# A change to a kernel

A Trainium2 kernel in raw Bass. Each change is traced through the code before it is run; then its result is given, and at the end why.

## The kernel

This version passes the check below. Parts that the changes do not touch are left out, as marked.

~~~python
import numpy as np
import concourse.bass as bass
# ... lines 3 to 8 stand in the diff
AX = mybir.AxisListType.X
P = 128
D = 128
J = 8
# ... lines 13 to 23 stand in the diff
RT = ((6, 17), (6,))
def program(nc, x, src, dst, ea, eps, We, be, W1, b1, bn_g, bn_b, bn_rm, bn_rv, W2, b2, ln_g, ln_b,
            Wm, Wself, out):
    N = x.shape[0]
    E = src.shape[0]
    G = -(-E // GE)
    PAIRS = G // 2
    assert G == 2 * PAIRS and N % (2 * CN) == 0
    DUP = G * GE - E
    CPAIRS = N // (2 * CN)
# ... lines 34 to 40 stand in the diff
        def sb(name, shape, dt=F32):
            return ctx.enter_context(nc.sbuf_tensor(name, shape, dt))
        def ps(name, shape):
            return ctx.enter_context(nc.psum_tensor(name, shape, F32))
        def sem(name):
            return ctx.enter_context(nc.semaphore(name))
        acc = sb("acc", [P, NPAD])
        iota = sb("iota", [P, NPAD])
        ident = sb("ident", [P, P])
# ... lines 50 to 62 left out
        rows = sb("rows", [P, 3, D])
        be_row = sb("be_row", [1, 3, D])
# ... lines 65 to 77 stand in the diff
        vmax = sb("vmax", [P, J])
        vmin = sb("vmin", [P, J])
        viol = sb("viol", [P, 4])
# ... lines 81 to 91 stand in the diff
        psM2 = ps("psM", [P, J, D])
# ... lines 93 to 99 stand in the diff
        s_wT = sem("s_wT")
        s_be = sem("s_be")
# ... lines 102 to 113 left out
        s_hot = sem("s_hot")
        s_seg = sem("s_seg")
        s_acc = sem("s_acc")
        s_chk = sem("s_chk")
        s_chkp = sem("s_chkp")
        s_flag = sem("s_flag")
# ... lines 120 to 126 left out
        g_z = [sem(f"g_z{l}") for l in range(2)]
        g_df = [sem(f"g_df{l}") for l in range(2)]
# ... lines 129 to 141 stand in the diff
        n_h1 = sem("n_h1")
        n_a1 = sem("n_a1")
        n_h2 = [sem(f"n_h2{l}") for l in range(2)]
        n_ch = [sem(f"n_ch{l}") for l in range(2)]
        n_sq = [sem(f"n_sq{l}") for l in range(2)]
        n_aT = sem("n_aT")
# ... lines 148 to 156 stand in the diff
        psN_node = psN[:, 0:TC, 0:NT]
        psM_node = psM2[0:NT, 0:TC, :]
        block = ctx.enter_context(nc.Block())
        def later(value):
            return not isinstance(value, int) or value > 0
        def edges(t, off):
            return t[bass.ds(off, GE)].rearrange("(p j) -> p j", j=J)
        def attrs(off):
            return ea[bass.ds(off, GE), :].rearrange("(p j) d -> p (j d)", j=J)
        def group_offset(i, b, last):
            return E - GE if last and b == 1 else i * (2 * GE) + b * GE
        def node_rows(t, c):
            return t[bass.ds(c * CN, CN), :].rearrange("(t p) d -> p t d", p=NT)
# ... lines 170 to 175 stand in the diff
            sp.dma_start(Ws_sb[:, :], Wself).then_inc(s_const, 16)
            for k, v in enumerate((b1, bn_g, bn_b, bn_rm, bn_rv)):
                sp.dma_start(cols[:, k:k + 1], v.rearrange("(p o) -> p o", o=1)).then_inc(s_const, 16)
            sp.dma_start(cols[:, 5:6], eps.rearrange("(a o) -> a o", o=1).broadcast_to([P, 1])).then_inc(s_const, 16)
            for k, v in enumerate((b2, ln_g, ln_b)):
                sp.dma_start(rows[:, k, :], v.rearrange("(o d) -> o d", o=1).broadcast_to([P, D])).then_inc(s_const, 16)
            sp.dma_start(be_row[:, 0, :], be.rearrange("(o d) -> o d", o=1)).then_inc(s_const, 16)
            sp.wait_ge(s_prep, 5)
            for k in range(3):
                sp.dma_start(be3[k:k + 1, :], be_part[0:1, k, :]).then_inc(s_be, 16)
            def load(i, b, last):
                off = group_offset(i, b, last)
# ... lines 188 to 195 stand in the diff
                    sp.wait_ge(s_tr[b], H * i)
                sp.dma_start(ea_sb[b][:, :, :].rearrange("p j d -> p (j d)"), attrs(off)).then_inc(s_ea[b], 16)
            for b in range(2):
                load(0, b, False)
            with sp.Fori(1, PAIRS - 1) as i:
                for b in range(2):
                    load(i, b, False)
            for b in range(2):
                load(PAIRS - 1, b, True)
            def general_loads(l, sp_off, g):
                if later(g * NW):
                    sp.wait_ge(g_acc[l], g * NW)
                sp.dma_start(srci[0][:, :], edges(src, sp_off)).then_inc(g_in[l], 16)
                sp.dma_start(dsti[0][:, :], edges(dst, sp_off)).then_inc(g_in[l], 16)
# ... lines 210 to 217 stand in the diff
                        general_loads(l, g * GE, g)
                    general_loads(l, E - GE, G - 1)
            general(0)
            def nodes(l, source, target):
                sp.wait_ge(s_done[l], 1)
                def step(i):
                    for b in range(2):
                        c = i * 2 + b
                        if later(16 * i):
                            sp.wait_ge(n_out[l][b], 16 * i)
                        sp.dma_start(xc[b][:, :, :], node_rows(source, c)).then_inc(n_x[l][b], 16)
                    for b in range(2):
                        c = i * 2 + b
                        sp.wait_ge(n_ch[l], c * CH[l] + CH[l])
                        sp.dma_start(node_rows(target, c), oc[b][:, :, :]).then_inc(n_out[l][b], 16)
                step(0)
                with sp.Fori(1, CPAIRS) as i:
                    step(i)
# ... lines 236 to 257 stand in the diff
        def _(pool):
# ... lines 259 to 270 stand in the diff
                for j in range(J):
                    pool.indirect_dma_start(rows_[:, j, :], None, table,
                                            bass.IndirectOffsetOnAxis(ap=idx[:, j:j + 1], axis=0)).then_inc(signal, 16)
            def group(i, b):
                pool.wait_ge(s_ix[b], 16 * i + 16)
                if later(H * i):
                    pool.wait_ge(s_pre[b], H * i)
                gather(x[:, :], srci[b], xg[b], s_xg[b])
            for b in range(2):
                group(0, b)
            with pool.Fori(1, PAIRS) as i:
# ... lines 282 to 289 stand in the diff
                        if later(g * NW):
                            pool.wait_ge(g_acc[l], g * NW)
                        gather(table, srci[0], xg[0], g_xg[l])
                    group(0)
# ... lines 294 to 327 stand in the diff
                for b in range(2):
                    group(i, b)
            act.wait_ge(s_flag, 1)
            v = act.value_load(flag[0:1, 0:1], min_val=0, max_val=1)
            with act.If(v == 1):
                def general_group(g):
                    for h in range(H):
                        act.wait_ge(g_tr, g * H + (h + 1))
# ... lines 336 to 346 left out
            def step(c):
# ... lines 348 to 352 left out
                for k in range(2):
                    act.wait_ge(n_ch[0], c * CH[0] + SQ[0][k])
                    nc.scalar.activation(z[:, 1, :, :], z[:, 0, :, :], ACT.Square).then_inc(n_sq[0], 1)
                    act.wait_ge(n_ch[0], c * CH[0] + RT[0][k])
                    nc.scalar.activation(st[:, 4, :], st[:, 3, :], ACT.Sqrt).then_inc(n_sq[0], 1)
# ... lines 358 to 363 stand in the diff
                    act.wait_ge(n_h2[1], c)
                nc.scalar.copy(aT[:, :, :], psN_node).then_inc(n_aT, 1)
                act.wait_ge(n_ch[1], c * CH[1] + SQ[1][0])
                nc.scalar.activation(z[:, 1, :, :], z[:, 0, :, :], ACT.Square).then_inc(n_sq[1], 1)
                act.wait_ge(n_ch[1], c * CH[1] + RT[1][0])
                nc.scalar.activation(st[:, 4, :], st[:, 3, :], ACT.Sqrt).then_inc(n_sq[1], 1)
            step(0)
            with act.Fori(1, 2 * CPAIRS) as c:
# ... lines 372 to 378 stand in the diff
            n = [0]
            def prep(ins):
                n[0] += 1
                ins.then_inc(s_prep, 1)
# ... lines 383 to 388 left out
            prep(nc.vector.tensor_scalar(one_eps[:, :], cols[:, 5:6], 1.0, None, ALU.add))
            prep(nc.vector.tensor_scalar(bn_t[:, 0:1], cols[:, 4:5], EPS, None, ALU.add))
            dve.wait_ge(s_bn, 1)
            prep(nc.vector.reciprocal(bn_t[:, 2:3], bn_t[:, 1:2]))
            prep(nc.vector.tensor_mul(bn_scale[:, :], bn_t[:, 2:3], cols[:, 1:2]))
# ... lines 394 to 405 stand in the diff
                return dve.value_load(idx[0:1, 0:1], min_val=0, max_val=N - 1)
            def masked(where, signal):
                nc.vector.tensor_mul(relm[:, 0, :], where, keep[:, :]).then_inc(signal, 1)
                dve.wait_ge(signal, 1)
# ... lines 410 to 415 stand in the diff
                base = base_of(dsti[b])
                if later(g):
                    dve.wait_ge(s_hot, g)
                nc.vector.tensor_scalar(rel[:, :], dsti[b][:, :], iota[:, bass.ds(base, 1)], None,
                                        ALU.subtract).then_inc(s_rel, 1)
                dve.wait_ge(s_rel, g * 3 + 1)
# ... lines 422 to 432 stand in the diff
                for h in range(H):
# ... lines 434 to 444 stand in the diff
                for b in range(2):
# ... lines 446 to 451 stand in the diff
                ins.then_inc(s_chk, 1)
                dve.wait_ge(s_chk, k[0])
            chk(nc.vector.tensor_reduce(viol[:, 0:1], vmax[:, :], axis=AX, op=ALU.max))
            chk(nc.vector.tensor_reduce(viol[:, 1:2], vmin[:, :], axis=AX, op=ALU.min))
# ... lines 456 to 462 stand in the diff
                dve.wait_ge(g_in[l], g * (48 - 16 * l) + (48 - 16 * l))
                if later(g * NW):
                    dve.wait_ge(g_acc[l], g * NW)
                nc.vector.tensor_copy(dstf[:, 0, :], dsti[0][:, :]).then_inc(g_df[l], 1)
                dve.wait_ge(g_df[l], g + 1)
                where = masked(dstf[:, 0, :], g_mask[l]) if last else dstf[:, 0, :]
                if l == 0:
                    dve.wait_ge(g_xg[l], g * (16 * J) + 16 * J)
                    if later(g * H):
                        dve.wait_ge(g_msg, g * H)
                    for h in range(H):
                        dve.wait_ge(g_mm, g * H + (h + 1))
                        nc.vector.tensor_add(pre[h][:, :, :], psM[h][:, :, :],
                                             xg[0][:, h * JH:(h + 1) * JH, :]).then_inc(g_pre, 1)
                dve.sem_inc(s_through, 1)
                with dve.Fori(0, NW) as w:
                    nc.vector.tensor_tensor(whot[:, :, :], where.unsqueeze(2).broadcast_to([P, J, WW]),
                                            iota[:, bass.ds(w * WW, WW)].unsqueeze(1).broadcast_to([P, J, WW]),
                                            ALU.is_equal).then_inc(g_hot[l], 1)
                    dve.wait_ge(g_seg[l], g * NW + w + 1)
                    nc.vector.tensor_add(acc[:, bass.ds(w * WW, WW)], acc[:, bass.ds(w * WW, WW)],
# ... lines 484 to 491 stand in the diff
                    general_group(l, 0, False)
                    with dve.Fori(1, G - 1) as g:
                        general_group(l, g, False)
                    general_group(l, G - 1, True)
                    dve.wait_ge(g_acc[l], G * NW)
# ... lines 497 to 502 stand in the diff
                    k[0] += 1
                    ins.then_inc(n_ch[l], 1)
                    dve.wait_ge(n_ch[l], c * CH[l] + k[0])
# ... lines 506 to 509 left out
            def norm(l, c, link, slot, which, result):
                link(nc.vector.tensor_reduce(st[:, 0, :], z[:, slot, :, :], axis=AX, op=ALU.add))
                link(nc.vector.tensor_scalar(st[:, 1, :], st[:, 0, :], 1.0 / D, None, ALU.mult))
                at = link(nc.vector.tensor_sub(z[:, 0, :, :], z[:, slot, :, :], per_row(1)))
# ... lines 514 to 516 left out
                at = link(nc.vector.tensor_scalar(st[:, 3, :], st[:, 2, :], 1.0 / D, EPS, ALU.mult, ALU.add))
# ... lines 518 to 523 left out
            def step(i):
                for b in range(2):
# ... lines 526 to 535 left out
                    if later(c * CH[0]):
                        dve.wait_ge(n_ch[0], c * CH[0])
# ... lines 538 to 542 left out
                    link(nc.vector.scalar_tensor_tensor(out=z[:, 3, :, :], in0=z[:, 2, :, :], scalar=0.0,
# ... lines 544 to 583 stand in the diff
                for b in range(2):
# ... lines 585 to 588 left out
                    nc.vector.tensor_copy(hT[:, :, :], acc[:, bass.ds(c * CN, CN)].rearrange(
                        "d (t n) -> d t n", t=TC)).then_inc(n_hT[1], 1)
                    dve.wait_ge(n_h2[1], c + 1)
                    if later(c * CH[1]):
                        dve.wait_ge(n_ch[1], c * CH[1])
# ... lines 594 to 596 left out
                    norm(1, c, link, 2, 0, oc[b][:, :, :])
            step(0)
            with dve.Fori(1, CPAIRS) as i:
                step(i)
# ... lines 601 to 612 stand in the diff
                        ins = nc.tensor.transpose(psT[h][:, j, :], ea_sb[b][:, h * JH + j, :], ident[:, :])
                    ins.then_inc(signal, 1)
            def project(h, signal):
                nc.tensor.matmul(psM[h][:, :, :], ones3[:, :], be3[:, :].unsqueeze(1).broadcast_to([3, JH, D]),
                                 start=True, stop=False)
                for j in range(JH):
                    ins = nc.tensor.matmul(psM[h][:, j, :], eaT[h][:, j, :], WeT[:, :], start=False,
                                           stop=j == JH - 1)
                ins.then_inc(signal, 1)
            def group(i, b):
                g = i * 2 + b
                pe.wait_ge(s_ea[b], 32 * i + 32)
# ... lines 625 to 635 stand in the diff
                for h in range(H):
                    pe.wait_ge(s_msg, g * 2 + (h + 1))
                    for j in range(JH):
                        ins = nc.tensor.matmul(psA[0][:, 0:W], msg[h][:, j, :], hot[:, h * JH + j, :],
                                               start=h + j == 0, stop=h * JH + j == J - 1)
                ins.then_inc(s_seg, 1)
            for b in range(2):
                group(0, b)
# ... lines 644 to 654 stand in the diff
                            pe.wait_ge(g_in[l], g * 48 + 48)
                            if later(g * H):
                                pe.wait_ge(g_eaT, g * H)
                            transpose_group(0, g_tr)
                            if later(g * H):
                                pe.wait_ge(g_pre, g * H)
                            for h in range(H):
                                pe.wait_ge(g_eaT, g * H + (h + 1))
# ... lines 663 to 667 left out
                        with pe.Fori(0, NW) as w:
                            pe.wait_ge(g_hot[l], g * NW + w + 1)
                            for j in range(J):
                                rows_ = msg[j // JH][:, j % JH, :] if l == 0 else xg[0][:, j, :]
                                ins = nc.tensor.matmul(psA[0][:, :], rows_, whot[:, j, :], start=j == 0,
# ... lines 673 to 678 left out
            def step(i):
                for b in range(2):
# ... lines 681 to 684 left out
                    for t in range(TC):
                        ins = nc.tensor.transpose(psN[:, t, 0:NT], xc[b][:, t, :], ident[0:NT, 0:NT])
# ... lines 687 to 690 left out
                    for t in range(TC):
                        ins = nc.tensor.matmul(psT2[:, t, 0:NT], W1T[:, :], hT[:, t, :], start=True, stop=True)
                    ins.then_inc(n_h1, 1)
                    pe.wait_ge(n_a1, c + 1)
                    if later(c * CH[0]):
                        pe.wait_ge(n_ch[0], c * CH[0])
                    for t in range(TC):
                        ins = nc.tensor.matmul(psM2[0:NT, t, :], aT[:, t, :], W2T[:, :], start=True, stop=True)
                    ins.then_inc(n_h2[0], 1)
# ... lines 700 to 720 stand in the diff
                    c = i * 2 + b
# ... lines 722 to 724 left out
                    for t in range(TC):
                        ins = nc.tensor.transpose(psN[:, t, 0:NT], xc[b][:, t, :], ident[0:NT, 0:NT])
                    ins.then_inc(n_xT[1], 1)
# ... lines 728 to 731 left out
                    for t in range(TC):
                        nc.tensor.matmul(psM2[0:NT, t, :], hT[:, t, :], Wm_sb[:, :], start=True, stop=False)
                        ins = nc.tensor.matmul(psM2[0:NT, t, :], aT[:, t, :], Ws_sb[:, :], start=False, stop=True)
# ... lines 735 to 757 left out
~~~

## The check

Each version is built for the chip and then run in the instruction-level simulator with its race detector on. The run must end, and the outputs must be finite and agree with the reference within bounds. A version can fail by a data race, a semaphore race, a deadlock, NaN or inf, wrong values, a read of memory that it has not written, or a refusal by the build. The simulator fills memory that was never written with NaN and refuses most reads of bytes that still belong to an earlier tile.

## Change 1, to the kernel above

~~~diff
--- before.py
+++ after.py
@@ -3,6 +3,7 @@
 from concourse import mybir
 F32 = mybir.dt.float32
 BF16 = mybir.dt.bfloat16
+F16 = mybir.dt.float16
 I32 = mybir.dt.int32
 ALU = mybir.AluOpType
 ACT = mybir.ActivationFunctionType
@@ -13,11 +14,21 @@
 H = 2
 JH = J // H
 GE = P * J
-W = 64
+W = 40
 WW = 512
 NT = 125
 TC = 5
 CN = NT * TC
+QN = 8
+QT = 4
+QG = 4
+HN = 50
+CB = HN * QN
+GW = QG * QN
+DG = 10
+HP = 10
+NP_ = HN // HP
+ROUND = 12582912.0
 EPS = 1e-5
 CH = (19, 8)
 SQ = ((4, 15), (4,))
@@ -34,7 +45,16 @@
     NW = -(-N // WW)
     NPAD = NW * WW
     assert NPAD >= N + W
+    KT = E // P
+    KREM = E - KT * P
+    KC = -(-(KT + 1) // P)
+    KPAD = KC * P
+    KFULL = KT // P
+    NQ = QG * G
+    DC = 10
+    assert HN * NT == N and DC * CN == N and DC * 2 * DG * GW >= N and NQ * QN >= N and KREM > 0
     x2_dram = nc.dram_tensor("x2_rows", (N, D), F32, kind="Internal").ap()
+    counts = nc.dram_tensor("counts", (G, P, HN * GW), F16, kind="Internal").ap()
     from contextlib import ExitStack
     ctx = ExitStack()
     with ctx:
@@ -65,13 +85,52 @@
         be_part = sb("be_part", [1, 3, D], BF16)
         be3 = sb("be3", [3, D], BF16)
         ones3 = sb("ones3", [3, P], BF16)
-        ea_sb = [sb(f"ea{b}", [P, J, D]) for b in range(2)]
+        reg = sb("reg", [P, 5760])
+        Rh = [reg[:, n * 800:(n + 1) * 800].bitcast(BF16).rearrange("p (t c) -> p t c", t=QT) for n in range(2)]
+        cbuf = [reg[:, 1600 + b * 800:2400 + b * 800].bitcast(F16).rearrange("p (t n) -> p t n", t=HN)
+                for b in range(2)]
+        Lh = [reg[:, 3200 + n * 256:3456 + n * 256].bitcast(BF16).rearrange("p (t c) -> p t c", t=QT)
+              for n in range(2)]
+        ea_sb = [reg[:, 3712 + b * 1024:4736 + b * 1024].rearrange("p (j d) -> p j d", j=J) for b in range(2)]
+        z = reg[0:NT, 0:2560].rearrange("p (s t d) -> p s t d", s=4, t=TC)
+        rest = reg[0:NT, 2560:3840].rearrange("p (s t d) -> p s t d", s=2, t=TC)
+        hT = reg[:, 3840:4465].rearrange("p (t n) -> p t n", t=TC)
+        aT = reg[:, 4480:5105].rearrange("p (t n) -> p t n", t=TC)
         srci = [sb(f"srci{b}", [P, J], I32) for b in range(2)]
         dsti = [sb(f"dsti{b}", [P, J], I32) for b in range(2)]
         xg = [sb(f"xg{b}", [P, J, D]) for b in range(2)]
-        eaT = [sb(f"eaT{h}", [P, JH, P]) for h in range(H)]
-        pre = [sb(f"pre{h}", [P, JH, D]) for h in range(H)]
-        msg = [sb(f"msg{h}", [P, JH, D]) for h in range(H)]
+        mix = sb("mix", [P, 9600])
+        parts = mix[0:NT, :].bitcast(BF16).rearrange("p (s t d) -> p s t d", s=3, t=HN)
+        lo_all = mix[:, 0:KPAD]
+        kk_all = mix[:, KPAD:2 * KPAD]
+        bq_all = mix[:, 2 * KPAD:3 * KPAD]
+        at = 3 * KPAD
+        eaT = [mix[:, at + h * 512:at + h * 512 + 512].rearrange("p (j e) -> p j e", j=JH) for h in range(H)]
+        at += 1024
+        pre = [mix[:, at + h * 512:at + h * 512 + 512].rearrange("p (j e) -> p j e", j=JH) for h in range(H)]
+        at += 1024
+        msg = [mix[:, at + h * 512:at + h * 512 + 512].rearrange("p (j e) -> p j e", j=JH) for h in range(H)]
+        assert at + 1024 <= 9600
+        big = sb("big", [P, 12800])
+        drow = big[:, 0:KPAD]
+        srow = big[:, KPAD:2 * KPAD]
+        drow_i, srow_i = drow.bitcast(I32), srow.bitcast(I32)
+        drow_f = big[:, 2 * KPAD:3 * KPAD]
+        srow_f = big[:, 3 * KPAD:4 * KPAD]
+        iota8 = big[:, 4 * KPAD:4 * KPAD + NQ]
+        below = big[:, 4 * KPAD + NQ:4 * KPAD + NQ + KC * NQ // 2].bitcast(BF16).rearrange("p (c q) -> p c q", c=KC)
+        assert 4 * KPAD + NQ + KC * NQ // 2 <= 12800
+        piece = [big[:, k * 1600:(k + 1) * 1600].bitcast(F16).rearrange("p (g t n) -> p g t n", g=DG, t=HP)
+                 for k in range(NP_)]
+        whot = big[:, 0:J * WW].rearrange("p (j w) -> p j w", j=J)
+        ones_col = sb("ones_col", [P, 1], BF16)
+        starts = sb("starts", [1, NQ], I32)
+        starts_f = sb("starts_f", [1, NQ])
+        tab = sb("tab", [P, CB], F16)
+        tab0 = sb("tab0", [P, P], F16)
+        key = [sb(f"key{n}", [P, 2, QT]) for n in range(2)]
+        found = sb("found", [P, QT])
+        fcol = sb("fcol", [P, 2])
         rel = sb("rel", [P, J])
         relm = sb("relm", [P, 2, J])
         hot = sb("hot", [P, J, W])
@@ -81,11 +140,7 @@
         flag_f = sb("flag_f", [1, 2])
         flag = sb("flag", [1, 1], I32)
         dstf = sb("dstf", [P, 2, J])
-        whot = sb("whot", [P, J, WW])
         xc = [sb(f"xc{b}", [NT, TC, D]) for b in range(2)]
-        hT = sb("hT", [P, TC, NT])
-        aT = sb("aT", [P, TC, NT])
-        z = sb("z", [NT, 4, TC, D])
         st = sb("st", [NT, 12, TC])
         oc = [sb(f"oc{b}", [NT, TC, D]) for b in range(2)]
         psT2 = ps("psT", [P, J, P])
@@ -93,7 +148,10 @@
         psT = [psT2[:, h * JH:(h + 1) * JH, :] for h in range(H)]
         psM = [psM2[:, h * JH:(h + 1) * JH, :] for h in range(H)]
         psA = [ps(f"psA{b}", [P, WW]) for b in range(2)]
-        psN = ps("psN", [P, 8, D])
+        psC2 = ps("psC", [P, 8, D])
+        psN = psC2
+        psC = [psC2[:, 4 * n:4 * n + 4, :].rearrange("p a b -> p (a b)")[:, 0:CB] for n in range(2)]
+        psS = [psM2[0:1, 4 * n:4 * n + 4, :].rearrange("p a b -> p (a b)")[:, 0:NQ // 2] for n in range(2)]
         s_const = sem("s_const")
         s_ioc = sem("s_ioc")
         s_prep = sem("s_prep")
@@ -129,13 +187,26 @@
         g_hot = [sem(f"g_hot{l}") for l in range(2)]
         g_seg = [sem(f"g_seg{l}") for l in range(2)]
         g_acc = [sem(f"g_acc{l}") for l in range(2)]
-        t_ix = [sem(f"t_ix{b}") for b in range(2)]
-        t_xg = [sem(f"t_xg{b}") for b in range(2)]
-        t_ld = sem("t_ld")
-        t_rel = sem("t_rel")
-        t_hot = sem("t_hot")
-        t_seg = [sem(f"t_seg{b}") for b in range(2)]
-        t_acc = sem("t_acc")
+        e_clr = sem("e_clr")
+        e_row = sem("e_row")
+        e_f = sem("e_f")
+        e_tr = sem("e_tr")
+        e_cp = sem("e_cp")
+        e_nm = sem("e_nm")
+        e_bl = sem("e_bl")
+        e_cnt = sem("e_cnt")
+        e_st = sem("e_st")
+        c_key = sem("c_key")
+        c_hot = sem("c_hot")
+        c_mm = sem("c_mm")
+        c_ev = sem("c_ev")
+        c_st = [sem(f"c_st{b}") for b in range(2)]
+        p_sp = sem("p_sp")
+        p_ld = [sem(f"p_ld{k}") for k in range(NP_)]
+        p_us = sem("p_us")
+        p_ev = sem("p_ev")
+        flag2 = sb("flag2", [1, 1], I32)
+        s_flag2 = sem("s_flag2")
         n_x = [[sem(f"n_x{l}{b}") for b in range(2)] for l in range(2)]
         n_xT = [sem(f"n_xT{l}") for l in range(2)]
         n_hT = [sem(f"n_hT{l}") for l in range(2)]
@@ -148,9 +219,7 @@
         n_out = [[sem(f"n_out{l}{b}") for b in range(2)] for l in range(2)]
         s_through = sem("s_through")
         s_acc0 = sem("s_acc0")
-        t_acc0 = sem("t_acc0")
         s_mask = sem("s_mask")
-        t_mask = sem("t_mask")
         g_mask = [sem(f"g_mask{l}") for l in range(2)]
         s_done = [sem(f"s_done{l}") for l in range(2)]
         psT_node = psT2[:, 0:TC, 0:NT]
@@ -170,6 +239,15 @@
         SMALL = 3 + 2 + 6 + 3 + 1
         @block.sync
         def _(sp):
+            sp.wait_ge(e_clr, 2)
+            cut = KFULL * P * P
+            for rows_i, t in ((drow_i, dst), (srow_i, src)):
+                sp.dma_start(rows_i[:, 0:KFULL * P].rearrange("p (c e) -> p c e", c=KFULL),
+                             t[0:cut].rearrange("(c p e) -> p c e", p=P, e=P)).then_inc(e_row, 16)
+                sp.dma_start(rows_i[0:KT - KFULL * P, KFULL * P:KPAD],
+                             t[cut:KT * P].rearrange("(p e) -> p e", e=P)).then_inc(e_row, 16)
+                sp.dma_start(rows_i[KT - KFULL * P:KT - KFULL * P + 1, KFULL * P:KFULL * P + KREM],
+                             t[KT * P:E].rearrange("(o e) -> o e", o=1)).then_inc(e_row, 16)
             for k, w in enumerate((We, W1, W2)):
                 sp.dma_start(wrow[:, k, :], w).then_inc(s_const, 16)
             sp.dma_start(Wm_sb[:, :], Wm).then_inc(s_const, 16)
@@ -188,8 +266,8 @@
                 if later(16 * J * i):
                     sp.wait_ge(s_xg[b], 16 * J * i)
                 sp.sem_inc(s_through, 1)
-                if later(2 * i):
-                    sp.wait_ge(s_acc, 2 * i)
+                if later(2 * i + b - 1):
+                    sp.wait_ge(s_acc, 2 * i + b - 1)
                 sp.dma_start(srci[b][:, :], edges(src, off)).then_inc(s_ix[b], 16)
                 sp.dma_start(dsti[b][:, :], edges(dst, off)).then_inc(s_ea[b], 16)
                 if later(H * i):
@@ -210,8 +288,8 @@
                 if l == 0:
                     sp.dma_start(ea_sb[0][:, :, :].rearrange("p j d -> p (j d)"), attrs(sp_off)).then_inc(g_in[l], 16)
             def general(l):
-                sp.wait_ge(s_flag, 1)
-                v = sp.value_load(flag[0:1, 0:1], min_val=0, max_val=1)
+                sp.wait_ge((s_flag, s_flag2)[l], 1)
+                v = sp.value_load((flag, flag2)[l][0:1, 0:1], min_val=0, max_val=1)
                 with sp.If(v == 1):
                     general_loads(l, 0, 0)
                     with sp.Fori(1, G - 1) as g:
@@ -236,22 +314,20 @@
                 for b in range(2):
                     sp.wait_ge(n_out[l][b], 16 * CPAIRS)
             nodes(0, x, x2_dram)
-            def load2(i, b, last):
-                off = group_offset(i, b, last)
-                if later(16 * J * i):
-                    sp.wait_ge(t_xg[b], 16 * J * i)
-                sp.sem_inc(s_through, 1)
-                if later(2 * i):
-                    sp.wait_ge(t_acc, 2 * i)
-                sp.dma_start(srci[b][:, :], edges(src, off)).then_inc(t_ix[b], 16)
-                sp.dma_start(dsti[b][:, :], edges(dst, off)).then_inc(t_ix[b], 16)
             for b in range(2):
-                load2(0, b, False)
-            with sp.Fori(1, PAIRS - 1) as i:
-                for b in range(2):
-                    load2(i, b, False)
-            for b in range(2):
-                load2(PAIRS - 1, b, True)
+                sp.wait_ge(c_st[b], 16 * PAIRS)
+            def dense_loads(c):
+                for h in range(2):
+                    for k in range(NP_):
+                        if later(c * (2 * NP_) + (h * NP_ + k - NP_ + 1)):
+                            sp.wait_ge(p_us, c * (2 * NP_) + (h * NP_ + k - NP_ + 1))
+                        sp.dma_start(piece[k][:, :, :, :],
+                                     counts[bass.ds(c * (2 * DG) + h * DG, DG), :, k * HP * GW:(k + 1) * HP * GW]
+                                     .rearrange("g p (t n) -> p g t n", t=HP)).then_inc(p_ld[k], 16)
+            dense_loads(0)
+            with sp.Fori(1, DC) as c:
+                dense_loads(c)
+            sp.wait_ge(p_ev, 2 * DC)
             general(1)
             nodes(1, x2_dram, out)
         @block.gpsimd
@@ -259,12 +335,19 @@
             pool.memset(ident[:, :], 0.0).then_inc(s_ioc, 1)
             pool.memset(keep[:, :], 1.0).then_inc(s_ioc, 1)
             pool.memset(ones3[:, :], 1.0).then_inc(s_ioc, 1)
-            pool.wait_ge(s_ioc, 3)
+            pool.memset(ones_col[:, :], 1.0).then_inc(s_ioc, 1)
+            pool.wait_ge(s_ioc, 4)
             pool.affine_select(out=ident[:, :], in_=ident[:, :], compare_op=ALU.not_equal, fill=1.0, base=0,
                                pattern=[[-1, P]], channel_multiplier=1).then_inc(s_ioc, 1)
             pool.affine_select(out=keep[:, :], in_=keep[:, :], compare_op=ALU.is_ge, fill=0.0, base=-DUP,
                                pattern=[[1, J]], channel_multiplier=J).then_inc(s_ioc, 1)
             pool.iota(iota[:, :], [[1, NPAD]], base=0, channel_multiplier=0,
+                      allow_small_or_imprecise_dtypes=True).then_inc(s_ioc, 1)
+            pool.iota(iota8, [[QN, NQ]], base=0, channel_multiplier=0,
+                      allow_small_or_imprecise_dtypes=True).then_inc(s_ioc, 1)
+            pool.iota(tab[:, :], [[1, CB]], base=1, channel_multiplier=0,
+                      allow_small_or_imprecise_dtypes=True).then_inc(s_ioc, 1)
+            pool.iota(tab0[:, :], [[1, P]], base=0, channel_multiplier=0,
                       allow_small_or_imprecise_dtypes=True).then_inc(s_ioc, 1)
             def gather(table, idx, rows_, signal):
                 pool.sem_inc(s_through, 1)
@@ -282,8 +365,8 @@
                 for b in range(2):
                     group(i, b)
             def general(l, table):
-                pool.wait_ge(s_flag, 1)
-                v = pool.value_load(flag[0:1, 0:1], min_val=0, max_val=1)
+                pool.wait_ge((s_flag, s_flag2)[l], 1)
+                v = pool.value_load((flag, flag2)[l][0:1, 0:1], min_val=0, max_val=1)
                 with pool.If(v == 1):
                     def group(g):
                         pool.wait_ge(g_in[l], g * (48 - 16 * l) + (48 - 16 * l))
@@ -294,34 +377,59 @@
                     with pool.Fori(1, G) as g:
                         group(g)
             general(0, x[:, :])
+            def split(i):
+                for b in range(2):
+                    c = i * 2 + b
+                    pool.wait_ge(n_ch[0], c * CH[0] + CH[0])
+                    part = [parts[:, k, bass.ds(c * TC, TC), :] for k in range(3)]
+                    pool.tensor_copy(part[0], oc[b][:, :, :]).then_inc(p_sp, 1)
+                    pool.wait_ge(p_sp, c * 5 + 1)
+                    pool.sem_inc(s_through, 1)
+                    pool.tensor_sub(rest[:, 0, :, :], oc[b][:, :, :], part[0]).then_inc(p_sp, 1)
+                    pool.wait_ge(p_sp, c * 5 + 2)
+                    pool.tensor_copy(part[1], rest[:, 0, :, :]).then_inc(p_sp, 1)
+                    pool.wait_ge(p_sp, c * 5 + 3)
+                    pool.sem_inc(s_through, 1)
+                    pool.tensor_sub(rest[:, 1, :, :], rest[:, 0, :, :], part[1]).then_inc(p_sp, 1)
+                    pool.wait_ge(p_sp, c * 5 + 4)
+                    pool.tensor_copy(part[2], rest[:, 1, :, :]).then_inc(p_sp, 1)
+            split(0)
+            with pool.Fori(1, CPAIRS) as i:
+                split(i)
             for b in range(2):
                 pool.wait_ge(n_out[0][b], 16 * CPAIRS)
-            def group2(i, b):
-                pool.wait_ge(t_ix[b], 32 * i + 32)
-                if later(i):
-                    pool.wait_ge(t_seg[b], i)
-                gather(x2_dram[:, :], srci[b], xg[b], t_xg[b])
-            for b in range(2):
-                group2(0, b)
-            with pool.Fori(1, PAIRS) as i:
-                for b in range(2):
-                    group2(i, b)
             general(1, x2_dram[:, :])
         @block.scalar
         def _(act):
+            for n_, (out_, ps_) in enumerate(((srow[:, 0:J * P], psT2[:, :, :]),
+                                              (srow[:, J * P:KPAD], psC2[:, 0:KC - J, :]),
+                                              (drow[:, 0:J * P], psM2[:, :, :]),
+                                              (drow[:, J * P:KPAD], psT2[:, 0:KC - J, :]))):
+                act.wait_ge(e_tr, n_ + 1)
+                nc.scalar.copy(out_.rearrange("p (c e) -> p c e", e=P), ps_).then_inc(e_cp, 1)
             act.wait_ge(s_prep, 7)
             nc.scalar.activation(bn_t[:, 1:2], bn_t[:, 0:1], ACT.Sqrt).then_inc(s_bn, 1)
             def group(i, b):
+                g = i * 2 + b
                 for h in range(H):
                     act.wait_ge(s_tr[b], H * i + h + 1)
                     if later(4 * i + 2 * b):
                         act.wait_ge(s_mm, 4 * i + 2 * b)
                     nc.scalar.copy(eaT[h][:, :, :], psT[h][:, :, :]).then_inc(s_eaT, 1)
+                if later(16 * i):
+                    act.wait_ge(c_st[b], 16 * i)
+                for q in range(QG):
+                    act.wait_ge(c_mm, g * QG + (q + 1))
+                    nc.scalar.copy(cbuf[b][:, :, q * QN:(q + 1) * QN],
+                                   psC[q % 2].rearrange("p (t n) -> p t n", t=HN)).then_inc(c_ev, 1)
                 for h in range(H):
                     act.wait_ge(s_pre[b], H * i + h + 1)
                     if later(2 * i + b):
                         act.wait_ge(s_seg, 2 * i + b)
                     nc.scalar.activation(msg[h][:, :, :], pre[h][:, :, :], ACT.Relu).then_inc(s_msg, 1)
+                act.wait_ge(c_ev, g * QG + QG)
+                act.dma_start(counts[bass.ds(g, 1), :, :].rearrange("g p f -> (g p) f"),
+                              cbuf[b][:, :, :].rearrange("p t n -> p (t n)")).then_inc(c_st[b], 16)
             for b in range(2):
                 group(0, b)
             with act.Fori(1, PAIRS) as i:
@@ -358,6 +466,14 @@
             step(0)
             with act.Fori(1, 2 * CPAIRS) as c:
                 step(c)
+            def dense(c):
+                for h in range(2):
+                    act.wait_ge(p_us, c * (2 * NP_) + NP_ * (h + 1))
+                    nc.scalar.copy(acc[:, bass.ds(c * (2 * DG * GW) + h * DG * GW, DG * GW)],
+                                   psA[h][:, 0:DG * GW]).then_inc(p_ev, 1)
+            dense(0)
+            with act.Fori(1, DC) as c:
+                dense(c)
             def step(c):
                 act.wait_ge(n_xT[1], c + 1)
                 if later(c):
@@ -372,7 +488,10 @@
                 step(c)
         @block.vector
         def _(dve):
+            nc.vector.memset(drow_i, -1).then_inc(e_clr, 1)
+            nc.vector.memset(srow_i, -1).then_inc(e_clr, 1)
             nc.vector.memset(acc[:, :], 0.0).then_inc(s_acc0, 1)
+            nc.vector.memset(found[:, :], 0.0).then_inc(s_acc0, 1)
             nc.vector.memset(vmax[:, :], 0.0).then_inc(s_acc0, 1)
             nc.vector.memset(vmin[:, :], 0.0).then_inc(s_acc0, 1)
             dve.wait_ge(s_const, 16 * SMALL)
@@ -394,12 +513,69 @@
             prep(nc.vector.tensor_sub(bn_t[:, 3:4], cols[:, 0:1], cols[:, 3:4]))
             prep(nc.vector.scalar_tensor_tensor(out=bn_bias[:, :], in0=bn_t[:, 3:4], scalar=bn_scale[:, :],
                                                 in1=cols[:, 2:3], op0=ALU.mult, op1=ALU.add))
-            dve.wait_ge(s_ioc, 6)
+            dve.wait_ge(s_ioc, 10)
             prep(nc.vector.tensor_scalar(keep1[:, :], keep[:, :], -1.0, None, ALU.add))
             dve.wait_ge(s_wT, 1)
             for k, t in enumerate((WeT, W1T, W2T)):
                 nc.vector.tensor_copy(t[:, :], psT[0][:, k, :]).then_inc(s_ready, 1)
-            dve.wait_ge(s_acc0, 3)
+            dve.wait_ge(s_acc0, 4)
+            dve.wait_ge(e_row, 96)
+            nc.vector.tensor_copy(srow_f, srow_i).then_inc(e_f, 1)
+            nc.vector.tensor_copy(drow_f, drow_i).then_inc(e_f, 1)
+            dve.wait_ge(e_f, 2)
+            dve.wait_ge(s_ioc, 10)
+            for c in range(KC):
+                nc.vector.tensor_scalar(below[:, c, :], iota8, drow_f[:, c * P:c * P + 1], None,
+                                        ALU.is_gt).then_inc(e_bl, 1)
+            m = [0]
+            def number(ins):
+                m[0] += 1
+                ins.then_inc(e_nm, 1)
+                dve.wait_ge(e_nm, m[0])
+            dve.wait_ge(e_cp, 2)
+            number(nc.vector.tensor_scalar(lo_all, srow, 1.0 / NT, 0.5 / NT - 0.5, ALU.mult, ALU.add))
+            number(nc.vector.tensor_scalar(kk_all, lo_all, ROUND, None, ALU.add))
+            number(nc.vector.tensor_scalar(kk_all, kk_all, -ROUND, None, ALU.add))
+            number(nc.vector.scalar_tensor_tensor(out=lo_all, in0=kk_all, scalar=-float(NT), in1=srow,
+                                                  op0=ALU.mult, op1=ALU.add))
+            dve.wait_ge(e_cp, 4)
+            number(nc.vector.tensor_scalar(srow, drow, 1.0 / QN, 0.5 / QN - 0.5, ALU.mult, ALU.add))
+            number(nc.vector.tensor_scalar(srow, srow, ROUND, None, ALU.add))
+            number(nc.vector.tensor_scalar(bq_all, srow, -ROUND, None, ALU.add))
+            number(nc.vector.scalar_tensor_tensor(out=drow, in0=bq_all, scalar=-float(QN), in1=drow,
+                                                  op0=ALU.mult, op1=ALU.add))
+            number(nc.vector.scalar_tensor_tensor(out=kk_all, in0=kk_all, scalar=float(QN), in1=drow,
+                                                  op0=ALU.mult, op1=ALU.add))
+            number(nc.vector.tensor_scalar(kk_all, kk_all, 1.0, None, ALU.add))
+            dve.wait_ge(e_cnt, 1)
+            for n_ in range(2):
+                nc.vector.tensor_scalar(starts_f[:, n_ * (NQ // 2):(n_ + 1) * (NQ // 2)], psS[n_],
+                                        -float(KPAD - KT), 0.0, ALU.add, ALU.max).then_inc(e_st, 1)
+            dve.wait_ge(e_st, 2)
+            nc.vector.tensor_scalar(starts[:, :], starts_f[:, :], float(KT + 1 - QT), None,
+                                    ALU.min).then_inc(e_st, 1)
+            dve.wait_ge(e_st, 3)
+            def block(g, q):
+                n_ = q % 2
+                dve.sem_inc(s_through, 1)
+                first = dve.value_load(starts[0:1, bass.ds(g * QG + q, 1)], min_val=0, max_val=KT + 1 - QT)
+                if later(g * QG + (q - 1)):
+                    dve.wait_ge(c_mm, g * QG + (q - 1))
+                    dve.wait_ge(c_hot, g * QG + (q - 1))
+                nc.vector.tensor_copy(key[n_][:, 0, :], lo_all[:, bass.ds(first, QT)]).then_inc(c_key, 1)
+                nc.vector.scalar_tensor_tensor(out=key[n_][:, 1, :], in0=bq_all[:, bass.ds(first, QT)],
+                                               scalar=iota[:, bass.ds(g * QG + q, 1)],
+                                               in1=kk_all[:, bass.ds(first, QT)],
+                                               op0=ALU.is_equal, op1=ALU.mult).then_inc(c_key, 1)
+                dve.wait_ge(c_key, g * (3 * QG) + (3 * q + 2))
+                nc.vector.scalar_tensor_tensor(out=found[:, :], in0=key[n_][:, 1, :], scalar=1.0, in1=found[:, :],
+                                               op0=ALU.min, op1=ALU.add).then_inc(c_key, 1)
+                for t in range(QT):
+                    nc.vector.tensor_scalar(Lh[n_][:, t, :], tab0[:, :], key[n_][:, 0, t:t + 1], None, ALU.is_equal)
+                    ins = nc.vector.tensor_scalar(Rh[n_][:, t, :], tab[:, :], key[n_][:, 1, t:t + 1], None,
+                                                  ALU.is_equal)
+                ins.then_inc(c_hot, 1)
+                dve.wait_ge(c_key, g * (3 * QG) + (3 * q + 3))
             hot_in1 = iota[:, 0:W].unsqueeze(1).broadcast_to([P, J, W])
             def base_of(idx):
                 dve.sem_inc(s_through, 1)
@@ -410,6 +586,13 @@
                 nc.vector.tensor_add(relm[:, 1, :], relm[:, 0, :], keep1[:, :]).then_inc(signal, 1)
                 dve.wait_ge(signal, 2)
                 return relm[:, 1, :]
+            def add(g, b):
+                base = base_of(dsti[b])
+                dve.wait_ge(s_seg, g + 1)
+                if later(g):
+                    dve.wait_ge(s_acc, g)
+                nc.vector.tensor_add(acc[:, bass.ds(base, W)], acc[:, bass.ds(base, W)],
+                                     psA[0][:, 0:W]).then_inc(s_acc, 1)
             def group(i, b, last):
                 g = i * 2 + b
                 dve.wait_ge(s_ea[b], 32 * i + 32)
@@ -422,11 +605,14 @@
                 nc.vector.tensor_tensor(vmax[:, :], vmax[:, :], rel[:, :], ALU.max).then_inc(s_rel, 1)
                 nc.vector.tensor_tensor(vmin[:, :], vmin[:, :], rel[:, :], ALU.min).then_inc(s_rel, 1)
                 dve.wait_ge(s_rel, g * 3 + 3)
-                where = masked(rel[:, :], s_mask) if last and b == 1 else rel[:, :]
-                if later(g):
-                    dve.wait_ge(s_seg, g)
-                nc.vector.tensor_tensor(hot[:, :, :], where.unsqueeze(2).broadcast_to([P, J, W]), hot_in1,
-                                        ALU.is_equal).then_inc(s_hot, 1)
+                for q in range(QG):
+                    block(g, q)
+                    if q == 1:
+                        if later(g):
+                            add(g - 1, 1 - b)
+                        where = masked(rel[:, :], s_mask) if last and b == 1 else rel[:, :]
+                        nc.vector.tensor_tensor(hot[:, :, :], where.unsqueeze(2).broadcast_to([P, J, W]), hot_in1,
+                                                ALU.is_equal).then_inc(s_hot, 1)
                 dve.wait_ge(s_xg[b], 16 * J * i + 16 * J)
                 if later(2 * g):
                     dve.wait_ge(s_msg, 2 * g)
@@ -434,11 +620,6 @@
                     dve.wait_ge(s_mm, g * 2 + (h + 1))
                     nc.vector.tensor_add(pre[h][:, :, :], psM[h][:, :, :],
                                          xg[b][:, h * JH:(h + 1) * JH, :]).then_inc(s_pre[b], 1)
-                dve.wait_ge(s_seg, g + 1)
-                if later(g):
-                    dve.wait_ge(s_acc, g)
-                nc.vector.tensor_add(acc[:, bass.ds(base, W)], acc[:, bass.ds(base, W)],
-                                     psA[0][:, 0:W]).then_inc(s_acc, 1)
             for b in range(2):
                 group(0, b, False)
             with dve.Fori(1, PAIRS - 1) as i:
@@ -446,6 +627,7 @@
                     group(i, b, False)
             for b in range(2):
                 group(PAIRS - 1, b, True)
+            add(G - 1, 1)
             k = [0]
             def chk(ins):
                 k[0] += 1
@@ -456,7 +638,10 @@
             chk(nc.vector.tensor_scalar(viol[:, 2:3], viol[:, 0:1], float(-(W - 1)), None, ALU.add))
             chk(nc.vector.tensor_scalar(viol[:, 3:4], viol[:, 1:2], -1.0, None, ALU.mult))
             chk(nc.vector.tensor_max(viol[:, 0:1], viol[:, 2:3], viol[:, 3:4]))
+            chk(nc.vector.tensor_reduce(fcol[:, 0:1], found[:, :], axis=AX, op=ALU.add))
             dve.wait_ge(s_chkp, 1)
+            chk(nc.vector.tensor_reduce(flag_f[:, 1:2], psA[1][0:1, P:2 * P], axis=AX, op=ALU.add))
+            nc.vector.tensor_scalar(flag2[:, :], flag_f[:, 1:2], float(E), None, ALU.not_equal).then_inc(s_flag2, 1)
             chk(nc.vector.tensor_reduce(flag_f[:, 0:1], psA[1][0:1, 0:P], axis=AX, op=ALU.max))
             nc.vector.tensor_scalar(flag[:, :], flag_f[:, 0:1], 0.0, None, ALU.is_gt).then_inc(s_flag, 1)
             def general_group(l, g, last):
@@ -484,8 +669,8 @@
                                          psA[0][:, :]).then_inc(g_acc[l], 1)
                     dve.wait_ge(g_acc[l], g * NW + w + 1)
             def general(l):
-                dve.wait_ge(s_flag, 1)
-                v = dve.value_load(flag[0:1, 0:1], min_val=0, max_val=1)
+                dve.wait_ge((s_flag, s_flag2)[l], 1)
+                v = dve.value_load((flag, flag2)[l][0:1, 0:1], min_val=0, max_val=1)
                 with dve.If(v == 1):
                     nc.vector.memset(acc[:, :], 0.0).then_inc(g_z[l], 1)
                     dve.wait_ge(g_z[l], 1)
@@ -497,6 +682,8 @@
             dve.wait_ge(s_acc, G)
             general(0)
             nc.vector.memset(st[:, 11, :], 0.0).then_inc(s_done[0], 1)
+            for b in range(2):
+                dve.wait_ge(c_st[b], 16 * PAIRS)
             def chain(l, c):
                 k = [0]
                 def link(ins):
@@ -544,40 +731,12 @@
                                                         in1=xc[b][:, :, :], op0=ALU.max, op1=ALU.add))
                     if later(16 * i):
                         dve.wait_ge(n_out[0][b], 16 * i)
+                        dve.wait_ge(p_sp, c * 5 - 5)
                     norm(0, c, link, 3, 1, oc[b][:, :, :])
             step(0)
             with dve.Fori(1, CPAIRS) as i:
                 step(i)
-            nc.vector.memset(acc[:, :], 0.0).then_inc(t_acc0, 1)
-            dve.wait_ge(t_acc0, 1)
-            def group2(i, b, last):
-                g = i * 2 + b
-                dve.wait_ge(t_ix[b], 32 * i + 32)
-                base = base_of(dsti[b])
-                if later(g):
-                    dve.wait_ge(t_hot, g)
-                nc.vector.tensor_scalar(rel[:, :], dsti[b][:, :], iota[:, bass.ds(base, 1)], None,
-                                        ALU.subtract).then_inc(t_rel, 1)
-                dve.wait_ge(t_rel, g + 1)
-                where = masked(rel[:, :], t_mask) if last and b == 1 else rel[:, :]
-                for bb, n_ in ((0, i + 1 if b else i), (1, i)):
-                    if later(n_):
-                        dve.wait_ge(t_seg[bb], n_)
-                nc.vector.tensor_tensor(hot[:, :, :], where.unsqueeze(2).broadcast_to([P, J, W]), hot_in1,
-                                        ALU.is_equal).then_inc(t_hot, 1)
-                dve.wait_ge(t_seg[b], i + 1)
-                if later(g):
-                    dve.wait_ge(t_acc, g)
-                nc.vector.tensor_add(acc[:, bass.ds(base, W)], acc[:, bass.ds(base, W)],
-                                     psA[0][:, 0:W]).then_inc(t_acc, 1)
-            for b in range(2):
-                group2(0, b, False)
-            with dve.Fori(1, PAIRS - 1) as i:
-                for b in range(2):
-                    group2(i, b, False)
-            for b in range(2):
-                group2(PAIRS - 1, b, True)
-            dve.wait_ge(t_acc, G)
+            dve.wait_ge(p_ev, 2 * DC)
             general(1)
             nc.vector.memset(st[:, 11, :], 0.0).then_inc(s_done[1], 1)
             def step(i):
@@ -601,12 +760,37 @@
         @block.tensor
         def _(pe):
             pe.wait_ge(s_const, 16 * SMALL)
-            pe.wait_ge(s_ioc, 6)
+            pe.wait_ge(s_ioc, 10)
             for k in range(3):
                 last_ = nc.tensor.transpose(psT[0][:, k, :], wrow[:, k, :], ident[:, :])
             last_.then_inc(s_wT, 1)
             pe.wait_ge(s_ready, 3)
+            pe.wait_ge(e_f, 2)
+            for n_, (in_, c0, out_) in enumerate(((srow_f, 0, psT2), (srow_f, J, psC2),
+                                                  (drow_f, 0, psM2), (drow_f, J, psT2))):
+                if n_ == 3:
+                    pe.wait_ge(e_cp, 1)
+                for c in range(c0, min(c0 + J, KC)):
+                    ins = nc.tensor.transpose(out_[:, c - c0, :], in_[:, c * P:(c + 1) * P], ident[:, :])
+                ins.then_inc(e_tr, 1)
+            pe.wait_ge(e_cp, 3)
+            pe.wait_ge(e_bl, KC)
+            for c in range(KC):
+                for n_ in range(2):
+                    ins = nc.tensor.matmul(psS[n_], ones_col[:, :], below[:, c, n_ * (NQ // 2):(n_ + 1) * (NQ // 2)],
+                                           start=c == 0, stop=c == KC - 1)
+            ins.then_inc(e_cnt, 1)
+            pe.wait_ge(e_cp, 4)
+            pe.wait_ge(e_st, 2)
             pe.wait_ge(s_be, 48)
+            def block(g, q):
+                pe.wait_ge(c_hot, g * QG + (q + 1))
+                if later(g * QG + (q - 1)):
+                    pe.wait_ge(c_ev, g * QG + (q - 1))
+                for t in range(QT):
+                    ins = nc.tensor.matmul(psC[q % 2], Lh[q % 2][:, t, :], Rh[q % 2][:, t, :], start=t == 0,
+                                           stop=t == QT - 1)
+                ins.then_inc(c_mm, 1)
             def transpose_group(b, signal):
                 for h in range(H):
                     for j in range(JH):
@@ -625,11 +809,14 @@
                 if later(2 * g):
                     pe.wait_ge(s_eaT, 2 * g)
                 transpose_group(b, s_tr[b])
+                block(g, 0)
                 if later(H * (i + b)):
                     pe.wait_ge(s_pre[1 - b], H * (i + b))
                 for h in range(H):
                     pe.wait_ge(s_eaT, g * 2 + (h + 1))
                     project(h, s_mm)
+                for q in range(1, QG):
+                    block(g, q)
                 pe.wait_ge(s_hot, g + 1)
                 if later(g):
                     pe.wait_ge(s_acc, g)
@@ -644,11 +831,12 @@
             with pe.Fori(1, PAIRS) as i:
                 for b in range(2):
                     group(i, b)
-            pe.wait_ge(s_chk, 5)
+            pe.wait_ge(s_chk, 6)
+            nc.tensor.matmul(psA[1][0:1, P:2 * P], fcol[:, 0:1], ident[:, :], start=True, stop=True)
             nc.tensor.matmul(psA[1][0:1, 0:P], viol[:, 0:1], ident[:, :], start=True, stop=True).then_inc(s_chkp, 1)
             def general(l):
-                pe.wait_ge(s_flag, 1)
-                v = pe.value_load(flag[0:1, 0:1], min_val=0, max_val=1)
+                pe.wait_ge((s_flag, s_flag2)[l], 1)
+                v = pe.value_load((flag, flag2)[l][0:1, 0:1], min_val=0, max_val=1)
                 with pe.If(v == 1):
                     def group(g):
                         if l == 0:
@@ -700,21 +888,23 @@
             step(0)
             with pe.Fori(1, CPAIRS) as i:
                 step(i)
-            def group2(i, b):
-                g = i * 2 + b
-                pe.wait_ge(t_hot, g + 1)
-                pe.wait_ge(t_xg[b], 16 * J * i + 16 * J)
-                if later(g):
-                    pe.wait_ge(t_acc, g)
-                for j in range(J):
-                    ins = nc.tensor.matmul(psA[0][:, 0:W], xg[b][:, j, :], hot[:, j, :], start=j == 0,
-                                           stop=j == J - 1)
-                ins.then_inc(t_seg[b], 1)
-            for b in range(2):
-                group2(0, b)
-            with pe.Fori(1, PAIRS) as i:
-                for b in range(2):
-                    group2(i, b)
+            def dense(c):
+                for h in range(2):
+                    if later(c * 2 + (h - 1)):
+                        pe.wait_ge(p_ev, c * 2 + (h - 1))
+                    for k in range(NP_):
+                        pe.wait_ge(p_ld[k], c * 32 + 16 * (h + 1))
+                        for t in range(HP):
+                            for part in range(3):
+                                ins = nc.tensor.matmul(
+                                    psA[h][:, 0:DG * GW].rearrange("p (g n) -> p g n", g=DG),
+                                    parts[:, part, k * HP + t, :], piece[k][0:NT, :, t, :],
+                                    start=k + t + part == 0, stop=k * HP + t == HN - 1 and part == 2)
+                        ins.then_inc(p_us, 1)
+            pe.wait_ge(p_sp, 5 * DC)
+            dense(0)
+            with pe.Fori(1, DC) as c:
+                dense(c)
             general(1)
             def step(i):
                 for b in range(2):
~~~

### Trace

1. Hunks in order.
- Constants: F16 added, W 64→40, new QN, QT, QG, HN, CB, GW, DG, HP, NP_, ROUND.
- `KT`, `KREM`, `KC`, `KPAD`, `NQ`, `DC`, and DRAM `counts` of (G, P, HN*GW).
- `reg`, `mix`, `big` carry aliased views. New: `ones_col`, `starts`, `tab`, `tab0`, `key`, `found`, `fcol`. `psN` becomes `psC2`, with `psC` views; the `psS` views lie on `psM2`.
- Semaphores `t_*` go; `e_*`, `c_*`, `p_*`, `s_flag2` come.
- Sync: six row loads on `e_row`, index waits shifted, `load2` replaced by `dense_loads`.
- Pool: three iotas, `ones_col`, `split` into `parts`; `group2` removed.
- Scalar: four copies on `e_cp` ahead of the BN Sqrt; count evacuation and store; `dense`.
- Vector: clears, row conversion, numbering, `block`, `add` moved, flag2, `group2` removed.
- Tensor: row transposes, counting matmuls, `block`, `dense`.

2. Sizes. `HN * NT == N` gives N = 6250, and NW = 13. `NQ * QN >= N` needs G ≥ 196. E is not printed; `KC - J` in the copies needs KC > 8. Taking E = 200000 as an example: KT = 1562, KREM = 64, KC = 13, KPAD = 1664, G = 196, NQ = 784. `big` then needs 6656 + 784 + 5096 = 12536 ≤ 12800, and `mix` needs 4992 + 3072 = 8064 ≤ 9600. One `psS` half is 392 fp32 and `psC` is 400, each within the 512 of a PSUM bank.

3. Row loads. `sp.wait_ge(e_clr, 2)` is met by two vector memsets that stand first on that queue. Six DMAs give `e_row` 96, matching `dve.wait_ge(e_row, 96)`. For the example, rows 0..1535 fill the first 12 chunks, partitions 0..25 of chunk 12 take the next 26 rows, and partition 26 takes 64 elements. The remainder stays -1, so no unwritten bytes reach `srow_f`.

4. Pool counts. Four memsets, two affine_selects and four iotas make 10; the vector and tensor queues wait `s_ioc` 10, and the pool's own wait moved from 3 to 4. The count agrees.

5. Does the start-up chain across engines complete? The vector queue, in order: clears, `dve.wait_ge(s_const, 16 * SMALL)`, the preps including `prep(nc.vector.tensor_scalar(bn_t[:, 0:1], ...))`, then `dve.wait_ge(s_bn, 1)`, then the reciprocal and the other BN preps, `dve.wait_ge(s_ioc, 10)`, the `keep1` prep, `dve.wait_ge(s_wT, 1)`, three `s_ready` copies, `dve.wait_ge(e_row, 96)`, and only then the two copies carrying `e_f`.

6. The increment of `s_bn` printed is on the scalar queue: `nc.scalar.activation(bn_t[:, 1:2], bn_t[:, 0:1], ACT.Sqrt).then_inc(s_bn, 1)`. In the old code that queue began with `act.wait_ge(s_prep, 7)`. The new loop stands before it and on its first trip executes `act.wait_ge(e_tr, 1)`. The Sqrt can therefore issue only after `e_tr` has reached 4 and all four copies have been issued. The vector wait on `s_bn` guards the reciprocal that reads `bn_t[:, 1:2]`, which this Sqrt writes, so no other producer fits it.

7. Who raises `e_tr`? On the tensor queue, `ins.then_inc(e_tr, 1)` follows `pe.wait_ge(s_ready, 3)` and `pe.wait_ge(e_f, 2)`. Both come from vector instructions placed after `dve.wait_ge(s_bn, 1)`. The values are: `s_bn` 0 with the vector queue waiting for 1; `e_tr` 0 with the scalar queue waiting for 1; `s_ready` 0 with the tensor queue waiting for 3. The cycle is vector → scalar → tensor → vector.

8. Could some queue slip past its wait? The overview page of the Trainium skill says each engine has its own instruction stream and the engines synchronize only through semaphores; the PSUM page calls the ScalarE and VectorE queues strict FIFO. So neither the Sqrt nor the `e_f` copies can pass the waits before them. The tensor queue's early transposes raise `s_wT`, which is awaited beyond the vector's blocked point. The sync queue finishes its row loads, but these do not raise `e_f`. Nothing breaks the ring.

9. Numbering, briefly. Row KT is partial, and KPAD-KT-1 padding rows carry -1. They count as below every threshold, so subtracting KPAD-KT leaves the real count minus one, clamped at 0. A padding edge gets bq = -1, key 0, and `tab` starts at 1, so it matches nothing. The largest key is 49*8+7+1 = 400 = CB. These indices are sound.

10. Flags. `chk` reaches 6 before `pe.wait_ge(s_chk, 6)`; `viol` and `fcol` go to separate columns of `psA[1]`, and the second start clears bits rather than data. `flag_f[:, 1:2]` is awaited through `chk` before flag2.

11. Alias `reg`: `z` covers both `Rh` and `cbuf`; the vector waits `c_st[b]` 16*PAIRS before the node phase, after the last counts stores. `rest` is written by the pool after `n_ch[0]`, hence after that wait too.

12. Dense reads. `counts[bass.ds(c * (2 * DG) + h * DG, DG)]` reaches entries 190..199 at c = 9, h = 1. With G = 196 entries 196..199 do not exist; with G = 200 they would. E is not printed, so this stays a possible out-of-bounds access.

13. Weighing. The ring of steps 5 to 8 holds on every schedule and is met in the prologue, before any edge group, gather or dense load. The read of step 12 depends on E. The forecast is a hang: vector held at `s_bn`, scalar at `e_tr`, tensor at `s_ready`.

Verdict before the run: it deadlocks (chance of passing: 3 in 100).

### Result

The version deadlocked.

~~~text
DeadlockException: Deadlock detected!
simulate(): machine quiescent with 21 timeline(s) still parked — deadlock:
  core 0 I-1166: parked on SemWait { wait: SyncWait { sync_type: semaphore, id: 105, ant_name: Some("s_bn"), wait_mode: sem_ge_imm, wait_value: Some(1), wait_reg: None }, receive_overhead_ns: 7 }
  core 0 I-3406: parked on SemWait { wait: SyncWait { sync_type: semaphore, id: 106, ant_name: Some("s_ready"), wait_mode: sem_ge_imm, wait_value: Some(3), wait_reg: None }, receive_overhead_ns: 12 }
  core 0 I-4804: parked on SemWait { wait: SyncWait { sync_type: semaphore, id: 124, ant_name: Some("s_acc"), wait_mode: sem_ge_reg, wait_value: None, wait_reg: Some("SP_tmp_97") }, receive_overhead_ns: 0 }
  core 0 I-507: parked on SemWait { wait: SyncWait { sync_type: semaphore, id: 109, ant_name: Some("s_ix0"), wait_mode: sem_ge_reg, wait_value: None, wait_reg: Some("Pool_tmp_503") }, receive_overhead_ns: 8 }
  core 0 I-850: parked on SemWait { wait: SyncWait { sync_type: semaphore, id: 150, ant_name: Some("e_tr"), wait_mode: sem_ge_imm, wait_value: Some(1), wait_reg: None }, receive_overhead_ns: 8 }
[cut]
~~~

## Trying a fix

Steps 5 to 8 found this ring: I-1166 holds at `s_bn` 1, I-3406 at `s_ready` 3 and I-850 at `e_tr` 1. The Sqrt needs only `s_prep` 7, so it must precede the row copies. The parked `s_acc` and `s_ix0` waits need separate explanations only if they survive.

~~~diff
--- before.py
+++ after.py
@@ -402,4 +402,6 @@
         @block.scalar
         def _(act):
+            act.wait_ge(s_prep, 7)
+            nc.scalar.activation(bn_t[:, 1:2], bn_t[:, 0:1], ACT.Sqrt).then_inc(s_bn, 1)
             for n_, (out_, ps_) in enumerate(((srow[:, 0:J * P], psT2[:, :, :]),
                                               (srow[:, J * P:KPAD], psC2[:, 0:KC - J, :]),
@@ -408,6 +410,4 @@
                 act.wait_ge(e_tr, n_ + 1)
                 nc.scalar.copy(out_.rearrange("p (c e) -> p c e", e=P), ps_).then_inc(e_cp, 1)
-            act.wait_ge(s_prep, 7)
-            nc.scalar.activation(bn_t[:, 1:2], bn_t[:, 0:1], ACT.Sqrt).then_inc(s_bn, 1)
             def group(i, b):
                 g = i * 2 + b
~~~

The Sqrt now waits only for vector preps placed before `s_bn`, so vector can reach `s_ready` and `e_f`, tensor can raise `e_tr`, and the four copies follow. No count or buffer changes. The remaining risk is a fault hidden behind the prologue, above all a race in the aliased `reg` and `big`. The traced waits there look sound, so passing is more likely than not. Chance of passing: 72 in 100.

The patched version passed the check.

The run confirms that the prologue completes and that no second fault shows under the check; the patched version was not run on a chip. The patch cures the ring by order alone and gives up no printed part of the change. That seven preps stand before the `s_bn` wait rests partly on left-out lines, though the passing kernel had the same wait and count. The pass also met the forecast's doubt about `counts`, without printing `G`.

## Why change 1 failed

The rule that decides the case is that each engine runs its own instruction stream and meets the others only through semaphores; it is in the Trainium skill's architecture page. Before the change the Sqrt stood at the head of the scalar queue, behind `act.wait_ge(s_prep, 7)` alone, and nothing it needed came from behind the vector's `s_bn` wait. A chip would hang on the same waits; not run there.

The trace in hindsight. The forecast was right, and steps 5 to 8 decided it.

Step 7 says "`s_ready` 0 with the tensor queue waiting for 3"; the three copies carrying it do stand after the `s_bn` wait, so that holds.

The example numbers of steps 2 and 3 rest on an assumed E, marked as such; step 12 leaves E open. Its doubt, entries 196 to 199 of `counts` if G is 196, concerns lines that the patched version keeps unchanged. That pass settles that the simulator reported no out-of-bounds read there, and G = 200 would fit it; E remains unprinted.

Step 6 infers the sole producer of `s_bn` from printed lines, with some vector preps left out. The pass after moving that one Sqrt agrees with it.

Two details need mending, and neither touches the forecast. Step 13 puts the ring before any gather. That holds for the order on the three queues of the ring, but it does not mean that no gather was issued. The message parks SP on `s_acc` and Pool on `s_ix0` with register values, so both were inside their loops: the loads and gathers of the first pair had been issued, and SP had passed its `s_xg` wait. Step 11 says that `z` covers `cbuf`, which is false in part: `z` ends at column 2560 of `reg`, so it covers `cbuf[0]` and only the first 160 columns of `cbuf[1]`, and `rest` lies over the others. The waits that step 11 names guard both.

To carry over. When a change inserts waits into an engine's queue, check each signal raised further down that queue: if the producers of the new waits themselves need that signal, the queues wait on one another for ever.
